# A change to a kernel

A Trainium2 kernel in raw Bass. Each change is traced through the code before it is run; then its result is given, and at the end why.

## The inputs

The reference program's inputs, by name, type and shape:

~~~text
x: float32 [8, 512, 256]
ctx_1024: float32 [8, 512, 256]
L0_attn_ln1_w: float32 [256]
L0_attn_ln1_b: float32 [256]
L0_attn_Wq: float32 [256, 256]
L0_attn_Wk: float32 [256, 256]
L0_attn_Wv: float32 [256, 256]
L0_attn_Wg: float32 [256, 256]
L0_attn_Wgk1: float32 [256, 16]
L0_attn_Wgk2: float32 [16, 256]
L0_attn_bgk2: float32 [256]
L0_attn_rms_w: float32 [64]
L0_attn_Wo: float32 [256, 256]
L0_attn_ln2_w: float32 [256]
L0_attn_ln2_b: float32 [256]
L0_attn_W1: float32 [256, 768]
L0_attn_b1: float32 [768]
L0_attn_W2: float32 [768, 256]
L0_attn_b2: float32 [256]
L0_xattn_wq_w: float32 [256, 256]
L0_xattn_wq_b: float32 [256]
L0_xattn_wk_w: float32 [256, 256]
L0_xattn_wk_b: float32 [256]
L0_xattn_wv_w: float32 [256, 256]
L0_xattn_wv_b: float32 [256]
L0_xattn_wo_w: float32 [256, 256]
L0_xattn_wo_b: float32 [256]
L0_ffn_gate_w: float32 [9, 256]
L0_ffn_dyn_gate_w: float32 [8, 128, 256]
L0_ffn_dyn_up_w: float32 [8, 128, 256]
L0_ffn_dyn_down_w: float32 [8, 256, 128]
L0_ffn_sh_gate_w: float32 [1, 512, 256]
L0_ffn_sh_up_w: float32 [1, 512, 256]
L0_ffn_sh_down_w: float32 [1, 256, 512]
L1_attn_norm_w: float32 [256]
L1_attn_in_proj_w: float32 [1288, 256]
L1_attn_conv_w: float32 [512, 4]
L1_attn_conv_b: float32 [512]
L1_attn_A_log: float32 [8]
L1_attn_D: float32 [8]
L1_attn_dt_bias: float32 [8]
L1_attn_out_proj_w: float32 [256, 512]
L1_xattn_T_field: float32 [32, 32, 16, 16]
L1_xattn_Wq_w: float32 [256, 256]
L1_xattn_Wq_b: float32 [256]
L1_xattn_Wo_w: float32 [256, 256]
L1_xattn_Wo_b: float32 [256]
L1_xattn_proj_w: float32 [24, 64]
L1_xattn_proj_b: float32 [24]
L1_xattn_geo_w: float32 [4]
L1_xattn_temperature: float32 []
L1_ffn_w_gate: int32 [768, 256]
L1_ffn_w_up: int32 [768, 256]
L1_ffn_w_down: int32 [256, 768]
~~~

## The kernel

This version passes the check below. Parts that the changes do not touch are left out, as marked.

~~~python
from contextlib import ExitStack
import concourse.bass as bass
from concourse import mybir
F32 = mybir.dt.float32
F32R = mybir.dt.float32r
I32 = mybir.dt.int32
U32 = mybir.dt.uint32
ALU = mybir.AluOpType
ACT = mybir.ActivationFunctionType
AX = mybir.AxisListType.X
PI = 3.141592653589793
TURN_HI = 6.28125
TURN_LO = 2 * PI - TURN_HI
ROUND = 12582912.0
P = 128
B, T, D = 8, 512, 256
NT = T // P
# ... lines 18 to 21 left out
NE, TOPK, CAP, TOP_P, JITTER = 8, 4, 640, 0.75, 0.1
SHF = 4
# ... lines 24 to 32 left out
def f3(v, c):
    return v.rearrange("p (c n) -> p c n", c=c)
# ... lines 35 to 38 left out
def times(v, n):
    return v.unsqueeze(1).to_broadcast([v.shape[0], n, v.shape[1]])
def counter():
    return iter(range(1, 1 << 20)).__next__
class Stage:
# ... lines 44 to 48 left out
    def sb(self, name, shape, dt=F32):
        return self.ctx.enter_context(self.nc.sbuf_tensor(f"{self.label}_{name}", [P] + shape, dt))
    def sem(self, name):
        if name not in self.sems:
            self.sems[name] = self.sems["keep"].enter_context(self.nc.semaphore(name))
        return self.sems[name]
# ... lines 55 to 61 left out
    def region(self, name):
        ring, i, _ = self.place[name]
        return self.rings[ring][i]
    def filling(self, name):
        return self.sem("psum_full_{}{}".format(*self.place[name]))
    def emptying(self, name):
        return self.sem("psum_free_{}{}".format(*self.place[name]))
    def full(self, name):
        return self.filling(name), self.place[name][2] + 1
    def emptied(self, name):
        return self.emptying(name), self.place[name][2] + 1
# ... lines 73 to 82 left out
def feature_major(st, name, w, col, rhs, tiles=2, m=P, kc=DC):
# ... lines 84 to 89 left out
def token_major(st, name, lhs, w, kc=DC, base=0):
# ... lines 91 to 98 left out
        self.st, self.s = st, s
# ... lines 100 to 108 left out
        nc, st, s = self.st.nc, self.st, self.s
# ... lines 110 to 127 left out
        nc, st, s = self.st.nc, self.st, self.s
# ... lines 129 to 137 left out
        nc, st, s = self.st.nc, self.st, self.s
# ... lines 139 to 152 left out
def copy_xT(st, act, name, xT, w=None, bias=None):
# ... lines 154 to 162 left out
def gla_layer(nc, A, K, psum, x_in, x_out, weights, SLOTS):
    with ExitStack() as ctx:
        st = Stage(nc, ctx, "gla", psum, K["sems"])
# ... lines 166 to 174 left out
            xT = Z["xT"] = st.sb(f"xT{s}", [DC, T])
# ... lines 176 to 195 left out
        with nc.Block() as block:
            @block.vector
            def _(dve):
                nth = counter()
                for s in SL:
                    nc.vector.memset(bufs[s]["Hs"][:], 0.0).then_inc(st.sem("zeroed"), 1)
                    dve.wait_ge(st.sem("zeroed"), nth())
                    nc.vector.memset(bufs[s]["ats"][:], 0.0).then_inc(st.sem("zeroed"), 1)
                    dve.wait_ge(st.sem("zeroed"), nth())
# ... lines 205 to 208 left out
        with nc.Fori(0, B // SLOTS) as turn:
            with nc.Block() as block:
# ... lines 211 to 295 left out
                def _(sp):
                    for s in SL:
                        sp.dma_start(bufs[s]["x"][:], tokens(x_in, turn * SLOTS + s)).then_inc(st.sem(f"x_in{s}"), 16)
# ... lines 299 to 303 left out
                def _(act):
# ... lines 305 to 309 left out
                    for s in SL:
# ... lines 311 to 326 left out
                        A_(Z["sg"], o[:], ACT.Silu).then_inc(st.emptying(f"g{s}"), 1)
# ... lines 328 to 361 left out
                def _(dve):
# ... lines 363 to 365 left out
                    for s in SL:
                        Z = bufs[s]
                        dve.wait_ge(st.sem(f"x_in{s}"), 16)
# ... lines 369 to 405 left out
                    for s in SL:
# ... lines 407 to 414 left out
                        V.tensor_copy(Z["eT"][:], f3(Z["E1"], 8)[:, :, P - 1]).then_inc(st.sem("dve_step"), 1)
                        dve.wait_ge(st.sem("dve_step"), nth())
                        V.tensor_tensor(f3(Z["kdec"], 8), Z["kp"][NSUB - 1], over(Z["eF"][:], P), ALU.mult).then_inc(
# ... lines 418 to 427 left out
                    for s in SL:
                        Z = bufs[s]
                        Hs, eT = Z["Hs"], Z["eT"]
                        def mask_scores(i):
# ... lines 432 to 436 left out
                            V.copy_predicated(Z["ats"][:, i % 2, :, :, :], causal,
                                              o[:, :, 0:D].rearrange("p r (c n) -> p r c n", c=DC)).then_inc(
# ... lines 439 to 455 left out
                    for s in SL:
                        Z = bufs[s]
                        dve.wait_ge(st.sem(f"o_sq{s}"), 1)
                        V.tensor_reduce(Z["orms"][:], f3(Z["osq"], 16), AX, ALU.add).then_inc(st.sem(f"o_ms{s}"), 1)
# ... lines 460 to 495 left out
                def _(pool):
                    nth = counter()
                    G = nc.gpsimd
                    for s in SL:
                        bufs[s]["norm"].gpsimd(pool, nth, K["neg_half"], 1e-5)
                    for s in SL:
                        Z = bufs[s]
                        pool.wait_ge(st.sem(f"x_in{s}"), 16)
                        G.tensor_tensor(Z["res"][:], Z["x"][:], times(K["b2"], NT), ALU.add).then_inc(
                            st.sem("pool_step"), 1)
                        pool.wait_ge(st.sem("pool_step"), nth())
                    for s in SL:
                        Z = bufs[s]
                        pool.wait_ge(st.sem(f"o_ms{s}"), 1)
                        G.tensor_scalar(Z["orms"][:], Z["orms"][:], 1.0 / 64, 1e-5, ALU.mult, ALU.add).then_inc(
                            st.sem("pool_step"), 1)
                        pool.wait_ge(st.sem("pool_step"), nth())
                        G.tensor_tensor(Z["orms"][:], Z["orms"][:], K["neg_half"][:], ALU.pow).then_inc(
                            st.sem(f"o_rms{s}"), 1)
                    for s in SL:
                        Z = bufs[s]
                        Z["norm"].gpsimd(pool, nth, K["neg_half"], 1e-5)
                        G.tensor_tensor(Z["res"][:], Z["res"][:], Z["x1"][:], ALU.add).then_inc(st.sem(f"res{s}"), 1)
# ... lines 519 to 521 left out
def xattn_layer(nc, A, K, psum, x_in, x_out, weights, SLOTS):
    with ExitStack() as ctx:
        st = Stage(nc, ctx, "xattn", psum, K["sems"], {"short": psum[0:REGIONS], "pv": [psum[REGIONS][:, 0, :]],
                                                       "rows": [psum[REGIONS][:, 1, :]]})
        ident = K["ident"]
        wq, wk, wv, wo = (weights[n] for n in ("xwq", "xwk", "xwv", "xwo"))
        XS, RING, STEPS, LEAD = 3, 5, 2 * NT, 16
        EL, QUADS = STEPS * XQ, B * XQ
        LAST = B * EL
        xs = [st.sb(f"x{i}", [NT, D]) for i in range(XS)]
        ctxTs = [st.sb(f"ctxT{i}", [DC, T]) for i in range(2)]
        xT = st.sb("xT", [DC, T])
# ... lines 534 to 586 left out
        with nc.Block() as block:
            @block.tensor
            def _(pe):
# ... lines 590 to 637 left out
                for u in steps:
# ... lines 639 to 649 left out
                    if (b := starts(u, XT)) is not None:
                        pe.wait_ge(st.sem(f"x_in{b % XS}"), 16 * (b // XS + 1))
                        transposes(st, pe, f"xT{b}", xs[b % XS], ident[:])
# ... lines 653 to 667 left out
            def _(sp):
                def load_x(b):
                    if b >= XS:
                        sp.wait_ge(st.sem("stored"), 16 * (b - XS + 1))
                    sp.dma_start(xs[b % XS][:], tokens(x_in, b)).then_inc(st.sem(f"x_in{b % XS}"), 16)
# ... lines 673 to 676 left out
                def stack(n):
# ... lines 678 to 683 left out
                    for dst, parts in ((qs, (qhi, qhi, qlo)), (ks, (khi, klo, khi))):
                        for r in range(2):
                            m = 16 * (2 * qd + r)
                            for k, src in enumerate(parts):
# ... lines 688 to 703 left out
                for u in steps:
# ... lines 705 to 708 left out
                    if (b := ends(u, OUT + 6)) is not None:
                        sp.wait_ge(st.sem("x_out"), b + 1)
                        sp.dma_start(tokens(x_out, b), xs[b % XS][:]).then_inc(st.sem("stored"), 16)
# ... lines 712 to 778 left out
            def _(dve):
# ... lines 780 to 812 left out
                for u in steps:
# ... lines 814 to 822 left out
                    if (b := ends(u, OUT)) is not None:
                        x = xs[b % XS]
# ... lines 825 to 831 left out
            def _(pool):
                nth = counter()
                for u in steps:
                    if (b := starts(u, XT)) is not None:
                        x = xs[b % XS]
                        pool.wait_ge(*st.full(f"xT{b}"))
                        nc.gpsimd.tensor_tensor(x[:], x[:], times(out_bias[:], NT), ALU.add).then_inc(
                            st.sem("biased"), 1)
                    if ends(u, OUT) is not None:
                        norm.gpsimd(pool, nth, K["neg_half"], 1e-5)
        st.zero_sems()
def moe_layer(nc, A, K, psum, x_in, x_out, weights, SLOTS):
    with ExitStack() as ctx:
        banks = [psum[REGIONS][:, i, :] for i in range(2)]
# ... lines 846 to 852 stand in the diff
        silu, h = st.sb("silu", [2, T]), [st.sb(f"h{i}", [SHF, T]) for i in range(2)]
        r, m = st.sb("rt", [24, NX, NE + 1]), st.sb("per_token", [13, NX])
        expert = r[:].rearrange("p i t e -> p (i t e)")
        xeT = [expert[:, i * 1280:i * 1280 + 1280].rearrange("p (c n) -> p c n", c=DC) for i in range(2)]
# ... lines 857 to 863 stand in the diff
        table, holds, ends = st.sb("table", [2, 3, P]), st.sb("holds", [2, CAP]), st.sb("ends", [2, 2])
        slot1, rank, spare = st.sb("slot1", [CAP]), st.sb("rank", [SP_]), st.sb("spare", [SP_])
# ... lines 866 to 872 stand in the diff
            @block.vector
            def _(dve):
                nth = counter()
                V = nc.vector
# ... lines 877 to 883 stand in the diff
            @block.gpsimd
            def _(pool):
                def line(out, pattern, base, by):
                    nc.gpsimd.iota(out, pattern=pattern, base=base, channel_multiplier=by,
                                   allow_small_or_imprecise_dtypes=True)
                line(rank8[:], [[-1, NE]], NE, 0)
                line(slot1[:], [[1, CAP]], 1, 0)
                line(rank[:], [[P, SP_]], 1, 1)
                line(spare[:], [[P, SP_]], B * T, 1)
                line(token_row[:], [[1, P]], 0, 0)
# ... lines 894 to 903 stand in the diff
                yield "xT", b, 0
# ... lines 905 to 942 stand in the diff
                if b:
                    yield "apply", b - 1, 0
        work = list(order())
        with nc.Block() as block:
            @block.tensor
            def _(pe):
                mm, tr = nc.tensor.matmul, nc.tensor.transpose
                logits = flat(psum[REGIONS][:, 0:1, :])
                for what, b, i in work:
                    if what == "xT":
                        pe.wait_ge(st.sem(f"x_in{b}"), 16)
                        transposes(st, pe, f"xT{b}", xs[:, b, :, :], ident[:])
                    elif what == "logits":
# ... lines 956 to 958 left out
                        for t in range(NT):
                            for c in range(DC):
                                last = mm(logits[:, 64 * b + 16 * t:64 * b + 16 * t + NE + 1],
# ... lines 962 to 964 left out
                    elif what in ("gate", "up"):
                        o = st.claim(f"gu{b}_{i}") if what == "gate" else st.region(f"gu{b}_{i}")
                        a, w = (0, wg) if what == "gate" else (1, wu)
                        for c in range(DC):
                            last = mm(o[:, a, :], w[:, c, (NE + i) * P:(NE + i) * P + P], xT[:, b, c, :],
                                      start=c == 0, stop=c == DC - 1)
                        if what == "up":
                            last.then_inc(st.filling(f"gu{b}_{i}"), 1)
                    elif what == "shared_down":
                        pe.wait_ge(*st.emptied(f"gu{b}_{SHF - 1}"))
                        o = flat(st.claim(f"down{b}")[:])
                        for t in range(NT):
                            for f in range(SHF):
                                last = mm(o[:, t * D:t * D + D], h[b % 2][:, f, t * P:t * P + P], wd[:, NE + f, :],
                                          start=f == 0, stop=f == SHF - 1)
                        last.then_inc(st.filling(f"down{b}"), 1)
                    elif what == "count":
                        pe.wait_ge(st.sem("masked"), 1)
                        o = st.claim("count", ring="bank")
                        for a, w in enumerate((tri, ones)):
# ... lines 985 to 987 left out
                    elif what == "turn":
                        pe.wait_ge(st.sem("weighed"), 1)
                        o = st.claim("table", ring="bank")
                        for g in range(2):
                            es = slice(EG * g, EG * g + EG)
# ... lines 993 to 997 left out
                        for g in range(2):
                            for a, v in enumerate((cum, reset)):
                                last = mm(o[:, 2 * g + a:2 * g + a + 1],
                                          v[0:1, EG * g:EG * g + EG, :].rearrange("p e t -> p (e t)"), ones[0:1, 0:1],
# ... lines 1002 to 1005 left out
                    elif what == "find":
                        if b == 0 and i == 0:
                            pe.wait_ge(st.sem("steps"), 1)
                        g, j = divmod(b, EG)
                        q = slice(32 * j, 32 * j + 32)
                        o = st.claim(f"find{b}_{i}", ring="bank")
                        mm(o[:, 0:3 * P], holds[q, g, i * P:i * P + P], table[q, g, :, :].rearrange("p a n -> p (a n)"),
                           start=True, stop=True).then_inc(st.filling(f"find{b}_{i}"), 1)
                    elif what == "turn_rows":
                        pe.wait_ge(st.sem(f"gathered{b % XE}"), 16 * SP_ * (b // XE + 1))
                        o = st.claim(f"xe{b}")
                        for c in range(DC):
                            for k in range(NT):
                                last = tr(o[:, c, k * P:k * P + P], xe[b % XE][:, k, c * P:c * P + P], ident[:])
                        last.then_inc(st.filling(f"xe{b}"), 1)
                        o = st.claim(f"xe_end{b}", ring="bank")
                        for c in range(DC):
                            last = tr(o[:, c * P:c * P + P], xe[b % XE][:, NT, c * P:c * P + P], ident[:])
                        last.then_inc(st.filling(f"xe_end{b}"), 1)
                    elif what == "hidden":
                        pe.wait_ge(*st.emptied(f"xe{b}"))
                        o = st.claim(f"gue{b}")
                        for a, w in enumerate((wg, wu)):
# ... lines 1029 to 1031 left out
                        last.then_inc(st.filling(f"gue{b}"), 1)
                        pe.wait_ge(*st.emptied(f"xe_end{b}"))
                        o = st.claim(f"gue_end{b}", ring="bank")
                        for a, w in enumerate((wg, wu)):
                            for c in range(DC):
                                last = mm(o[:, a * P:a * P + P], w[:, c, b * P:b * P + P], xeT[b % 2][:, c, T:CAP],
                                          start=c == 0, stop=c == DC - 1)
                        last.then_inc(st.filling(f"gue_end{b}"), 1)
                    elif what == "down":
                        pe.wait_ge(*st.emptied(f"gue{b}"))
                        o = flat(st.claim(f"ye{b}")[:])
                        for k in range(NT):
                            last = mm(o[:, k * D:k * D + D], he[b % 2][:, k * P:k * P + P], wd[:, b, :],
                                      start=True, stop=True)
                        last.then_inc(st.filling(f"ye{b}"), 1)
                        pe.wait_ge(*st.emptied(f"gue_end{b}"))
                        o = st.claim(f"ye_end{b}", ring="bank")
                        mm(o[:, 0:D], he[b % 2][:, T:CAP], wd[:, b, :], start=True, stop=True).then_inc(
                            st.filling(f"ye_end{b}"), 1)
            @block.sync
# ... lines 1052 to 1066 stand in the diff
                sp.wait_ge(st.sem("stored"), 16 * B)
            @block.scalar
            def _(act):
                A_ = nc.scalar.activation
                for what, b, i in work:
                    if what == "xT":
                        act.wait_ge(*st.full(f"xT{b}"))
                        A_(xT[:, b, :, :], st.region(f"xT{b}")[:], ACT.Copy).then_inc(st.emptying(f"xT{b}"), 1)
                    elif what == "up":
                        n = SHF * b + i
                        act.wait_ge(*st.full(f"gu{b}_{i}"))
                        if n >= 2:
                            act.wait_ge(*st.emptied("gu{}_{}".format(*divmod(n - 2, SHF))))
                        A_(silu[:, n % 2, :], st.region(f"gu{b}_{i}")[:, 0, :], ACT.Silu).then_inc(st.sem("silu"), 1)
                    elif what == "shared_down":
                        act.wait_ge(*st.full(f"down{b}"))
                        A_(xT[:, b, :, :], st.region(f"down{b}")[:], ACT.Copy).then_inc(st.emptying(f"down{b}"), 1)
                    elif what == "exp":
                        act.wait_ge(st.sem("expo"), b + 1)
                        v = r[:, 14:18, :, 0:NE].rearrange("p k t e -> p (k t) e") if b == 0 else r[:, 21, :, :]
                        A_(v, v, ACT.Exp).then_inc(st.sem("exped"), 1)
                    elif what == "find":
                        n = SP_ * b + i
                        act.wait_ge(*st.full(f"find{b}_{i}"))
                        if n >= 2:
                            act.wait_ge(*st.emptied("find{}_{}".format(*divmod(n - 2, SP_))))
                        A_(ranks[:, n % 2, :], st.region(f"find{b}_{i}")[:, 0:P], ACT.Copy).then_inc(st.sem("ranked"), 1)
                    elif what == "apply":
                        act.wait_ge(st.sem("shifts"), b + 1)
                        for t in range(NT):
                            last = A_(xs[:, b, t, :], xs[:, b, t, :], ACT.Identity, scale=norms[b % 2].rstd[:, t:t + 1],
                                      bias=shift[:, b % 2, t:t + 1])
# ... lines 1099 to 1106 stand in the diff
                        act.wait_ge(*st.full(f"xe_end{b}"))
                        A_(xeT[b % 2][:, :, T:CAP], f3(st.region(f"xe_end{b}")[:, 0:2 * P], DC), ACT.Copy).then_inc(
# ... lines 1109 to 1119 stand in the diff
                TT, TS, STT, RED = V.tensor_tensor, V.tensor_scalar, V.scalar_tensor_tensor, V.tensor_reduce
                nth = counter()
                def step(ins):
                    ins.then_inc(st.sem("dve_step"), 1)
                    dve.wait_ge(st.sem("dve_step"), nth())
                def tile(i):
                    return r[:, i, :, 0:NE]
                def spread(i, n=NE):
# ... lines 1128 to 1130 left out
                def routing():
# ... lines 1132 to 1134 left out
                    for k in range(TOPK):
                        step(RED(m[:, k, :], left, AX, ALU.max))
                        step(TT(work1, left, spread(k), ALU.is_equal))
                        step(TT(work1, work1, times(rank8[:], NX), ALU.mult))
# ... lines 1139 to 1159 left out
                    step(TT(m[:, 6:9, :], m[:, 6:9, :], m[:, 4:5, :].to_broadcast([P, 3, NX]), ALU.mult))
# ... lines 1161 to 1184 left out
                    within, total = (o[:, a * 256:a * 256 + 256].rearrange("p (t e) -> p e t", e=NE) for a in range(2))
# ... lines 1186 to 1194 left out
                    taken = r[:, TAKEN, :, 0:NE].rearrange("p t e -> p e t")
                    step(STT(taken, run[:], CAP + 0.5, mask[:].rearrange("p t e -> p e t"), ALU.is_le, ALU.mult))
# ... lines 1197 to 1201 left out
                    step(TT(r[:, OUT, :, :], r[:, OUT, :, :], spread(4, NE + 1), ALU.subtract))
# ... lines 1203 to 1209 left out
                    TT(weight[:, :, NE:NE + 1], r[:, OUT, :, NE:NE + 1], m[:, 4, :].unsqueeze(2), ALU.mult)
                    step(TT(tile(OUT), tile(RW), tile(TAKEN), ALU.mult))
                    TT(by_expert.rearrange("p (e t) -> p t e", e=NE), tile(OUT), spread(5), ALU.mult).then_inc(
# ... lines 1213 to 1233 left out
                for what, b, i in work:
                    if what == "logits" and b == B - 1:
                        dve.wait_ge(*st.full("logits"))
                        o = f3(st.region("logits")[:, 0:16 * NX], NX)
                        V.tensor_copy(r[:, 0, :, :], o[:, :, 0:NE + 1]).then_inc(st.emptying("logits"), 1)
# ... lines 1239 to 1241 left out
                    elif what == "up":
                        n = SHF * b + i
                        dve.wait_ge(st.sem("silu"), n + 1)
                        if b >= 2 and i == 0:
                            dve.wait_ge(*st.full(f"down{b - 2}"))
                        TT(h[b % 2][:, i, :], silu[:, n % 2, :], st.region(f"gu{b}_{i}")[:, 1, :], ALU.mult).then_inc(
                            st.emptying(f"gu{b}_{i}"), 1)
                    elif what == "begin":
                        dve.wait_ge(*st.emptied(f"down{b}"))
                        y = flat(xT[:, b, :, :]).rearrange("p (t d) -> p t d", t=NT)
                        for t in range(NT):
                            last = STT(xs[:, b, t, :], y[:, t, :], weight[:, NT * b + t, NE:NE + 1], xs[:, b, t, :],
                                       ALU.mult, ALU.add)
# ... lines 1255 to 1260 stand in the diff
                            accum_out=ids[:, b, i:i + 1])
                        STT(picked[:, 1, :], ranks[:, n % 2, :], rank[:, i:i + 1], o[:, P:2 * P], ALU.is_equal, ALU.mult,
                            accum_out=wslot[:, b, i:i + 1]).then_inc(st.emptying(f"find{b}_{i}"), 1)
                        dve.wait_ge(*st.emptied(f"find{b}_{i}"))
                    elif what == "gather":
                        V.tensor_copy(source[:, b, :], ids[:, b, :]).then_inc(st.sem("sources"), 1)
                        dve.wait_ge(st.sem("sources"), b + 1)
                        step(TT(ids[:, b, :], ids[:, b, :], spare[:], ALU.subtract))
# ... lines 1269 to 1283 stand in the diff
                            dve.wait_ge(st.sem("added"), 16 * SP_ * (b - 1))
                        o = flat(st.region(f"ye{b}")[:])
                        for k in range(NT):
                            last = TS(ye[b % 2][:, k, :], o[:, k * D:k * D + D], wslot[:, b, k:k + 1], None, ALU.mult)
                        last.then_inc(st.emptying(f"ye{b}"), 1)
                        dve.wait_ge(*st.full(f"ye_end{b}"))
# ... lines 1290 to 1296 stand in the diff
                    elif what == "apply":
                        norm = norms[b % 2]
                        dve.wait_ge(st.sem(f"rstd{b % 2}"), b // 2 + 1)
                        if b >= 2:
                            dve.wait_ge(st.sem("x_out"), b - 1)
                        STT(shift[:, b % 2, :], norm.mv[:, :, 0], -1.0, norm.rstd[:], ALU.mult, ALU.mult).then_inc(
                            st.sem("shifts"), 1)
            @block.gpsimd
            def _(pool):
                G = nc.gpsimd
                nth = counter()
                def gather(e):
# ... lines 1309 to 1327 stand in the diff
                        pool.wait_ge(*st.emptied(f"ye{b}"))
                        for k in range(SP_):
# ... lines 1330 to 1335 stand in the diff
                        norms[b % 2].gpsimd(pool, nth, K["neg_half"], 1e-5)
        st.zero_sems()
def mamba_layer(nc, A, K, psum, x_in, x_out, weights, SLOTS):
    with ExitStack() as ctx:
        st = Stage(nc, ctx, "mamba", psum, K["sems"])
        ident, tri, ones = K["ident"], K["tri"], K["ones"]
# ... lines 1342 to 1344 left out
        x, normed, xT = st.sb("x", [NT, D]), st.sb("normed", [NT, D]), st.sb("xT", [DC, T])
# ... lines 1346 to 1355 left out
        with nc.Block() as block:
# ... lines 1357 to 1365 left out
            def _(pool):
                nc.gpsimd.memset(sel8[:], 0.0).then_inc(st.sem("zeroed"), 1)
                pool.wait_ge(st.sem("zeroed"), 1)
# ... lines 1369 to 1374 left out
        with nc.Fori(0, B // SLOTS) as turn:
            with nc.Block() as block:
# ... lines 1377 to 1448 left out
                def _(sp):
                    sp.dma_start(x[:], tokens(x_in, turn)).then_inc(st.sem("x_in"), 16)
# ... lines 1451 to 1454 left out
                def _(act):
# ... lines 1456 to 1461 left out
                    for f in range(MF):
                        if f % 2 == 0:
                            act.wait_ge(*st.emptied(f"xs{f // 2}"))
# ... lines 1465 to 1469 left out
                    for i in range(2):
                        act.wait_ge(*st.full(f"z{i}"))
                        o = st.region(f"z{i}")
                        A_(zs[:, 2 * i:2 * i + 2, :], o[:], ACT.Silu).then_inc(st.emptying(f"z{i}"), 1)
                    for f in range(MF):
                        act.wait_ge(st.sem("conv_taps"), f + 1)
                        A_(xh[:, f, :], xh[:, f, :], ACT.Silu).then_inc(st.sem("conv_out"), 1)
# ... lines 1477 to 1488 left out
                def _(dve):
                    V = nc.vector
                    nth = counter()
                    dve.wait_ge(st.sem("x_in"), 16)
# ... lines 1493 to 1495 left out
                    V.tensor_tensor(f3(z_, NT), f3(o[:, 1, 0:NT * MH], NT), times(K["dt_bias"], NT), ALU.add).then_inc(
# ... lines 1497 to 1500 left out
                    for i in range(2):
                        dve.wait_ge(*st.full(f"xs{i}"))
                        o = st.region(f"xs{i}")
                        V.tensor_copy(xr[:, 2 * i:2 * i + 2, 4:T + 4], o[:]).then_inc(st.emptying(f"xs{i}"), 1)
# ... lines 1505 to 1507 left out
                    V.tensor_tensor(f3(dtA, NT), f3(dt, NT), times(a_neg[:], NT), ALU.mult).then_inc(st.sem("dtA"), 1)
# ... lines 1509 to 1527 left out
                    V.tensor_tensor(cbm[:], f3(o[:, 0, :], NT), times(tri[:], NT), ALU.mult).then_inc(
                        st.emptying("cb"), 1)
                    for i in range(2):
                        dve.wait_ge(*st.full(f"x_tok{i}"))
                        o = st.region(f"x_tok{i}")
                        for a in range(2):
                            t = 2 * i + a
                            last = V.tensor_tensor(f3(dtx[:, t, :], MH), f3(o[:, a, :], MH),
# ... lines 1536 to 1589 left out
                def _(pool):
                    G = nc.gpsimd
# ... lines 1592 to 1605 left out
def psi_layer(nc, A, K, psum, x_in, x_out, weights, SLOTS):
    with ExitStack() as ctx:
        st = Stage(nc, ctx, "psi", psum, K["sems"], {"short": psum[0:REGIONS], "pv": [psum[REGIONS][:, i, :]
                                                                                      for i in range(2)]})
# ... lines 1610 to 1612 left out
        xs = [st.sb(f"x{i}", [NT, D]) for i in range(XS)]
# ... lines 1614 to 1633 left out
        with nc.Block() as block:
            @block.vector
            def _(dve):
# ... lines 1637 to 1645 left out
                V.memset(proj[:], 0.0).then_inc(st.sem("zeroed"), 1)
# ... lines 1647 to 1656 left out
            def _(sp):
                sp.wait_ge(st.sem("zeroed"), 1)
# ... lines 1659 to 1707 left out
        with nc.Block() as block:
            @block.tensor
            def _(pe):
                mm, tr = nc.tensor.matmul, nc.tensor.transpose
                for what, b, i in work:
                    if what == "xT":
                        pe.wait_ge(st.sem(f"x_in{b % XS}"), 16 * (b // XS + 1))
# ... lines 1715 to 1774 left out
            def _(sp):
                def load_x(b):
                    if b >= XS:
                        sp.wait_ge(st.sem("stored"), 16 * (b - XS + 1))
                    sp.dma_start(xs[b % XS][:], tokens(x_in, b)).then_inc(st.sem(f"x_in{b % XS}"), 16)
# ... lines 1780 to 1797 left out
                for what, b, i in work:
# ... lines 1799 to 1802 left out
                    elif what == "norm":
                        sp.wait_ge(st.sem("x_out"), b + 1)
                        sp.dma_start(tokens(x_out, b), xs[b % XS][:]).then_inc(st.sem("stored"), 16)
# ... lines 1806 to 1994 left out
            def _(pool):
                G = nc.gpsimd
# ... lines 1997 to 2000 left out
                for what, b, i in work:
                    if what == "xT":
                        x = xs[b % XS]
                        pool.wait_ge(*st.full(f"xT{b}"))
                        G.tensor_tensor(x[:], x[:], times(K["pWo_b"], NT), ALU.add).then_inc(st.sem("biased"), 1)
                    elif what == "features" and i == 1:
                        pool.wait_ge(st.sem("n2"), b + 1)
                        step(G.tensor_scalar(n2[:, 1, :], n2[:, 0, :], 1e-6, None, ALU.add))
                        G.tensor_tensor(n2[:, 1, :], n2[:, 1, :], half, ALU.pow).then_inc(st.sem("norms"), 1)
# ... lines 2010 to 2012 left out
def ffn_layer(nc, A, K, psum, x_in, x_out, weights, SLOTS):
    with ExitStack() as ctx:
        st = Stage(nc, ctx, "ffn", psum, K["sems"])
# ... lines 2016 to 2032 left out
        with nc.Fori(0, B // SLOTS) as turn:
            with nc.Block() as block:
                @block.tensor
                def _(pe):
                    for s in SL:
                        pe.wait_ge(st.sem(f"x_in{s}"), 16)
                        transposes(st, pe, f"xT{s}", bufs[s]["x"], ident[:])
                    for s in SL:
                        pe.wait_ge(*st.emptied(f"xT{s}"))
                        for e in range(HF):
# ... lines 2043 to 2047 left out
                            last.then_inc(st.filling(f"gu{s}_{e}"), 1)
                    for s in SL:
                        pe.wait_ge(*st.emptied(f"gu{s}_{HF - 3}"))
                        pe.wait_ge(*st.emptied(f"gu{s}_{HF - 2}"))
                        pe.wait_ge(*st.emptied(f"gu{s}_{HF - 1}"))
                        token_major(st, f"down{s}", bufs[s]["h"], wide["w_down"], kc=HF)
                @block.sync
                def _(sp):
                    for s in SL:
                        sp.dma_start(bufs[s]["x"][:], tokens(x_in, turn * SLOTS + s)).then_inc(st.sem(f"x_in{s}"), 16)
# ... lines 2058 to 2062 left out
                def _(act):
                    for s in SL:
                        copy_xT(st, act, f"xT{s}", bufs[s]["xT"])
                    for s in SL:
                        for e in range(HF):
                            act.wait_ge(*st.full(f"gu{s}_{e}"))
                            o = st.region(f"gu{s}_{e}")
                            if e >= 2:
                                act.wait_ge(*st.emptied(f"gu{s}_{e - 2}"))
                            nc.scalar.activation(bufs[s]["silu"][:, e % 2, :], o[:, 0, :], ACT.Silu).then_inc(
                                st.sem(f"silu{s}"), 1)
                @block.vector
                def _(dve):
                    nth = counter()
                    for s in SL:
                        for e in range(HF):
                            dve.wait_ge(*st.full(f"gu{s}_{e}"))
                            o = st.region(f"gu{s}_{e}")
                            dve.wait_ge(st.sem(f"silu{s}"), e + 1)
                            nc.vector.tensor_tensor(bufs[s]["h"][:, e, :], bufs[s]["silu"][:, e % 2, :],
                                                    o[:, 1, :], ALU.mult).then_inc(st.emptying(f"gu{s}_{e}"), 1)
                    for s in SL:
                        Z = bufs[s]
                        dve.wait_ge(*st.full(f"down{s}"))
# ... lines 2087 to 2089 left out
                        dve.wait_ge(*st.emptied(f"down{s}"))
# ... lines 2091 to 2130 left out
def build(nc, A, out, run=6):
    with ExitStack() as ctx:
        def sb(name, shape, dt=F32):
            return ctx.enter_context(nc.sbuf_tensor(name, [P] + shape, dt))
# ... lines 2135 to 2139 left out
        cleared = ctx.enter_context(nc.semaphore("psum_cleared"))
# ... lines 2141 to 2166 left out
        with nc.Block() as block:
# ... lines 2168 to 2175 left out
            def _(pool):
# ... lines 2177 to 2181 left out
                G = nc.gpsimd
# ... lines 2183 to 2194 left out
            def _(dve):
                for r in range(REGIONS + 1):
                    nc.vector.memset(psum[r][:], 0.0).then_inc(cleared, 1)
                dve.wait_ge(cleared, REGIONS + 1)
# ... lines 2199 to 2247 left out
~~~

## The check

Each version is built for the chip and then run in the instruction-level simulator with its race detector on. The run must end, and the outputs must be finite and agree with the reference within bounds. A version can fail by a data race, a semaphore race, a deadlock, NaN or inf, wrong values, a read of memory that it has not written, or a refusal by the build. The simulator fills memory that was never written with NaN and refuses most reads of bytes that still belong to an earlier tile.

## Change 1, to the kernel above

~~~diff
--- before.py
+++ after.py
@@ -846,7 +846,7 @@
         st = Stage(nc, ctx, "moe", psum, K["sems"], {"short": psum[0:REGIONS], "bank": banks})
         ident, tri, ones = K["ident"], K["tri"], K["ones"]
         gate, wg, wu, wd = weights["gate"], weights["egate"], weights["eup"], weights["edown"]
-        NX, EG, SP_, XE = B * NT, 4, CAP // P, 3
+        NX, EG, SP_, XE = B * NT, 4, CAP // P, 6
         rows = x_in.rearrange("b t d -> (b t) d")
         sums = nc.dram_tensor("moe_sums", (B * T + CAP, D), F32, kind="Internal").ap()
         xs, xT = st.sb("x", [B, NT, D]), st.sb("xT", [B, DC, T])
@@ -857,7 +857,9 @@
         he = [expert[:, 2560 + i * CAP:2560 + i * CAP + CAP] for i in range(2)]
         ye = [expert[:, 3840 + i * 1280:3840 + i * 1280 + 1280].rearrange("p (k d) -> p k d", k=SP_) for i in range(2)]
         by_expert = r[:, 22, :, :].rearrange("p t e -> p (t e)")[:, 0:NE * NX]
-        xe = [st.sb(f"xe{i}", [SP_, D]) for i in range(XE)]
+        xe = [st.sb(f"xe{i}", [SP_, D])[:] for i in range(XE - 3)]
+        used = xT[:].rearrange("p b c n -> p (b c n)")
+        xe += [used[:, i * 1280:i * 1280 + 1280].rearrange("p (k d) -> p k d", k=SP_) for i in range(3)]
         rank8, reset = st.sb("rank8", [NE]), st.sb("reset", [NE, NX])
         run, cum = st.sb("run", [NE, NX]), st.sb("cum", [NE, NX])
         weight, mask = st.sb("weight", [NX, NE + 1]), st.sb("mask", [NX, NE])
@@ -866,7 +868,7 @@
         token_row, base_row = st.sb("token_row", [P]), st.sb("base_row", [P])
         ids, wslot = st.sb("ids", [NE, SP_]), st.sb("wslot", [NE, SP_])
         source, target = st.sb("source", [NE, SP_], U32), st.sb("target", [NE, SP_], U32)
-        picked, ranks = st.sb("picked", [2, P]), f3(expert[:, 0:2 * P], 2)
+        picked, ranks = st.sb("picked", [2, P]), f3(expert[:, 6400:6400 + 2 * P], 2)
         shift = st.sb("shift", [2, NT])
         norms = [Norm(st, s) for s in range(2)]
         with nc.Block() as block:
@@ -877,7 +879,7 @@
                 def step(ins):
                     ins.then_inc(st.sem("dve_step"), 1)
                     dve.wait_ge(st.sem("dve_step"), nth())
-                V.memset(ye[0], 0.0).then_inc(st.sem("zeroed"), 1)
+                V.memset(picked[:], 0.0)
                 step(V.memset(reset[:], 1.0))
                 V.memset(reset[:, :, 0:1], 0.0)
                 V.memset(weight[:], 0.0)
@@ -894,10 +896,7 @@
                 line(base_row[:], [[0, EG], [P, NX]], 0, 0)
             @block.sync
             def _(sp):
-                sp.wait_ge(st.sem("zeroed"), 1)
-                sp.dma_start(sums[B * T:, :].rearrange("(k p) d -> p k d", p=P), ye[0]).then_inc(st.sem("cleared"), 16)
                 weights.arrive(sp)
-                sp.wait_ge(st.sem("cleared"), 16)
         st.zero_sems()
         def order():
             for b in range(B):
@@ -905,38 +904,40 @@
                 if b:
                     yield "logits", b - 1, 0
             yield "logits", B - 1, 0
-            found = [(e, k) for e in range(NE) for k in range(SP_)]
+            turned = {18: 0, 19: 1, 20: 2, 21: 3, 23: 4, 24: 5, 25: 6, 26: 7}
             for u in range(B * SHF):
                 b, f = divmod(u, SHF)
-                finds = found[5 * (u - 16) // 2:5 * (u - 15) // 2] if u >= 16 else []
+                finds = [(u - 15, k) for k in range(SP_)] if 15 <= u < 15 + NE else []
+                if u in turned:
+                    yield "turn_rows", turned[u], 0
                 yield "gate", b, f
-                for n, (e, k) in enumerate(finds):
-                    if n == 1:
-                        yield "up", b, f
+                for e, k in finds[0:2]:
                     yield "find", e, k
-                    if k == SP_ - 1:
-                        yield "gather", e, 0
-                if not finds:
-                    yield "up", b, f
+                yield "up", b, f
+                for e, k in finds[2:4]:
+                    yield "find", e, k
+                if u in turned:
+                    yield "hidden", turned[u], 0
                 if f == 1 and b:
                     yield "shared_down", b - 1, 0
+                if u - 1 in turned:
+                    yield "down", turned[u - 1], 0
+                    yield "add", turned[u - 1], 0
+                for e, k in finds[4:]:
+                    yield "find", e, k
+                    yield "gather", e, 0
                 if u < 8:
                     yield "route", u, 0
                 yield from {7: [("exp", 0, 0)], 8: [("route", 8, 0)], 9: [("route", 9, 0)], 11: [("count", 0, 0)],
                             12: [("route", 10, 0)], 13: [("exp", 1, 0), ("route", 11, 0)],
                             14: [("turn", 0, 0), ("route", 12, 0)]}.get(u, [])
                 for a in range(B - 1):
-                    if u == max(14 + 2 * a, SHF * a + 7):
+                    if u == max(14 + a, SHF * a + 7):
                         yield "begin", a, 0
             yield "shared_down", B - 1, 0
-            yield "turn_rows", 0, 0
             yield "begin", B - 1, 0
-            for e in range(NE):
-                yield "hidden", e, 0
-                if e + 1 < NE:
-                    yield "turn_rows", e + 1, 0
-                yield "down", e, 0
-                yield "add", e, 0
+            for b in range(B):
+                yield "finish", b, 0
             for b in range(B + 1):
                 if b < B:
                     yield "measure", b, 0
@@ -1052,15 +1053,10 @@
             def _(sp):
                 for b in range(B):
                     sp.dma_start(xs[:, b, :, :], tokens(x_in, b)).then_inc(st.sem(f"x_in{b}"), 16)
-                for b in range(B):
-                    sp.wait_ge(st.sem("begun"), b + 1)
-                    sp.dma_start(sums[b * T:b * T + T, :].rearrange("(t p) d -> p t d", p=P), xs[:, b, :, :]).then_inc(
-                        st.sem("sums_out"), 16)
-                sp.wait_ge(st.sem("sums_out"), 16 * B)
-                sp.wait_ge(st.sem("added"), 16 * SP_ * NE)
-                for b in range(B):
-                    sp.dma_start(xs[:, b, :, :], sums[b * T:b * T + T, :].rearrange("(t p) d -> p t d", p=P)).then_inc(
-                        st.sem(f"x_in{b}"), 16)
+                zeros = picked[:].rearrange("p a n -> p (a n)")
+                for n in range((B * T + CAP) // T + 1):
+                    part = sums[n * T:min(n * T + T, B * T + CAP), :].rearrange("(t p) d -> p t d", p=P)
+                    sp.dma_start(part, times(zeros, part.shape[1])).then_inc(st.sem("zeroed"), 16)
                 for b in range(B):
                     sp.wait_ge(st.sem("x_out"), b + 1)
                     sp.dma_start(tokens(x_out, b), xs[:, b, :, :]).then_inc(st.sem("stored"), 16)
@@ -1099,8 +1095,6 @@
                         last.then_inc(st.sem("x_out"), 1)
                     elif what == "turn_rows":
                         act.wait_ge(*st.full(f"xe{b}"))
-                        if b == 0:
-                            act.wait_ge(*st.emptied(f"find{NE - 1}_{SP_ - 1}"))
                         if b >= 2:
                             act.wait_ge(*st.full(f"gue_end{b - 2}"))
                         A_(xeT[b % 2][:, :, 0:T], st.region(f"xe{b}")[:], ACT.Copy).then_inc(st.emptying(f"xe{b}"), 1)
@@ -1109,11 +1103,11 @@
                             st.emptying(f"xe_end{b}"), 1)
                     elif what == "hidden":
                         act.wait_ge(*st.full(f"gue{b}"))
-                        act.wait_ge(*st.emptied(f"gue{b - 1}" if b else f"gu{B - 1}_{SHF - 2}"))
-                        A_(silu[:, 0, :], st.region(f"gue{b}")[:, 0, :], ACT.Silu).then_inc(st.sem("silu"), 1)
+                        if b >= 2:
+                            act.wait_ge(*st.full(f"ye_end{b - 2}"))
+                        A_(he[b % 2][:, 0:T], st.region(f"gue{b}")[:, 0, :], ACT.Silu).then_inc(st.sem("silu_e"), 1)
                         act.wait_ge(*st.full(f"gue_end{b}"))
-                        act.wait_ge(*st.emptied(f"gue_end{b - 1}" if b else f"gu{B - 1}_{SHF - 1}"))
-                        A_(silu[:, 1, 0:P], st.region(f"gue_end{b}")[:, 0:P], ACT.Silu).then_inc(st.sem("silu"), 1)
+                        A_(he[b % 2][:, T:CAP], st.region(f"gue_end{b}")[:, 0:P], ACT.Silu).then_inc(st.sem("silu_e"), 1)
             @block.vector
             def _(dve):
                 V = nc.vector
@@ -1255,6 +1249,8 @@
                         last.then_inc(st.sem("begun"), 1)
                     elif what == "find":
                         n = SP_ * b + i
+                        if n == 0:
+                            dve.wait_ge(st.sem("zeroed"), 16 * 10)
                         dve.wait_ge(st.sem("ranked"), n + 1)
                         o = st.region(f"find{b}_{i}")
                         STT(picked[:, 0, :], ranks[:, n % 2, :], rank[:, i:i + 1], o[:, 2 * P:3 * P], ALU.is_equal, ALU.mult,
@@ -1269,15 +1265,12 @@
                         step(STT(ids[:, b, :], wslot[:, b, :], 0.0, ids[:, b, :], ALU.is_gt, ALU.mult))
                         TT(target[:, b, :], ids[:, b, :], spare[:], ALU.add).then_inc(st.sem("targets"), 1)
                     elif what == "hidden":
-                        n = SHF * B + 2 * b
-                        dve.wait_ge(st.sem("silu"), n + 1)
-                        if b >= 2:
-                            dve.wait_ge(*st.full(f"ye_end{b - 2}"))
-                        TT(he[b % 2][:, 0:T], silu[:, 0, :], st.region(f"gue{b}")[:, 1, :], ALU.mult).then_inc(
+                        dve.wait_ge(st.sem("silu_e"), 2 * b + 1)
+                        TT(he[b % 2][:, 0:T], he[b % 2][:, 0:T], st.region(f"gue{b}")[:, 1, :], ALU.mult).then_inc(
                             st.emptying(f"gue{b}"), 1)
-                        dve.wait_ge(st.sem("silu"), n + 2)
-                        TT(he[b % 2][:, T:CAP], silu[:, 1, 0:P], st.region(f"gue_end{b}")[:, P:2 * P], ALU.mult).then_inc(
-                            st.emptying(f"gue_end{b}"), 1)
+                        dve.wait_ge(st.sem("silu_e"), 2 * b + 2)
+                        TT(he[b % 2][:, T:CAP], he[b % 2][:, T:CAP], st.region(f"gue_end{b}")[:, P:2 * P],
+                           ALU.mult).then_inc(st.emptying(f"gue_end{b}"), 1)
                     elif what == "down":
                         dve.wait_ge(*st.full(f"ye{b}"))
                         if b >= 2:
@@ -1290,7 +1283,7 @@
                         TS(ye[b % 2][:, NT, :], st.region(f"ye_end{b}")[:, 0:D], wslot[:, b, NT:NT + 1], None,
                            ALU.mult).then_inc(st.emptying(f"ye_end{b}"), 1)
                     elif what == "measure":
-                        dve.wait_ge(st.sem(f"x_in{b}"), 32)
+                        dve.wait_ge(st.sem(f"finished{b}"), 16)
                         if b >= 2:
                             dve.wait_ge(st.sem("shifts"), b - 1)
                         norms[b % 2].moments(dve, nth, xs[:, b, :, :])
@@ -1309,19 +1302,19 @@
                     pool.wait_ge(st.sem("sources"), e + 1)
                     if e >= XE:
                         pool.wait_ge(*st.full(f"xe_end{e - XE}"))
+                    elif e >= XE - 3:
+                        pool.wait_ge(st.sem("begun"), e - 1)
                     for k in range(SP_):
                         G.indirect_dma_start(xe[e % XE][:, k, :], None, rows,
                                              bass.IndirectOffsetOnAxis(ap=source[:, e, k:k + 1], axis=0)).then_inc(
                                                  st.sem(f"gathered{e % XE}"), 16)
                 for what, b, i in work:
-                    if what == "gather" and b < XE:
+                    if what == "gather":
                         gather(b)
-                    elif what == "turn_rows" and b + XE < NE:
-                        gather(b + XE)
                     elif what == "add":
+                        pool.wait_ge(st.sem("targets"), b + 1)
                         if b == 0:
-                            pool.wait_ge(st.sem("targets"), NE)
-                            pool.wait_ge(st.sem("sums_out"), 16 * B)
+                            pool.wait_ge(st.sem("zeroed"), 16 * 10)
                         else:
                             pool.wait_ge(st.sem("added"), 16 * SP_ * b)
                         pool.wait_ge(*st.emptied(f"ye_end{b}"))
@@ -1330,6 +1323,11 @@
                             G.indirect_dma_start(sums, bass.IndirectOffsetOnAxis(ap=target[:, b, k:k + 1], axis=0),
                                                  ye[b % 2][:, k, :], None, compute_op=ALU.add).then_inc(
                                                      st.sem("added"), 16)
+                    elif what == "finish":
+                        pool.wait_ge(st.sem("added"), 16 * SP_ * NE)
+                        pool.wait_ge(st.sem("begun"), b + 1)
+                        G.dma_start(xs[:, b, :, :], sums[b * T:b * T + T, :].rearrange("(t p) d -> p t d", p=P),
+                                    accum_op=ALU.add).then_inc(st.sem(f"finished{b}"), 16)
                     elif what == "measure":
                         if b >= 2:
                             pool.wait_ge(st.sem("x_out"), b - 1)
~~~

### Trace

1. Hunks in order.
 - `XE` goes 3 to 6. `xe[3..5]` become views of `xT` at 0:1280, 1280:2560 and 2560:3840.
 - `ranks` moves from `expert[0:256]` to `expert[6400:6656]`.
 - The first block now clears `picked`, not `ye[0]`, and the `sums` tail DMA with its "cleared" waits goes.
 - `order()` interleaves finds, gathers, turn_rows, hidden, down and add with the shared expert, and adds "finish".
 - SP fills `sums` with zeros ("zeroed"). The copies of `xs` into and out of `sums` go.
 - ACT writes Silu straight into `he` on semaphore "silu_e".
 - DVE multiplies `he` in place, waits "zeroed" at find 0, and "measure" waits "finished".
 - Pool gathers in work order, waits "targets" per expert, and "finish" is an accumulating DMA into `xs`.

2. Zero source. `V.memset(picked[:], 0.0)` carries no increment; who orders it before SP reads it? The read sits in the next `nc.Block()`, after the first block ends and `st.zero_sems()`. Pool's `line(rank8[:], ...)` likewise has no increment shown and feeds DVE in the later block, so the block boundary is the crossing. The body of `zero_sems` is left out.

3. Zero counts. `B*T+CAP` = 4736 = 9*512+128, so `range(4736 // 512 + 1)` gives n = 0..9. n=0 covers rows 0:512 with t=4; n=9 covers 4608:4736 with t=1. Ten DMAs give 160, and both waits are `16 * 10`, the full total, so partial completions cannot satisfy them. Shapes are [128,4,256] against `times(zeros, 4)`. The step-0 dim is a source, which the Trainium skill allows in its DMA rules (a source may repeat). DVE waits 160 at n == 0 before overwriting `picked`; Pool waits 160 before add 0.

4. `xT` aliasing. Each batch takes 2*512 = 1024 elements of 8192. Slot 3 covers batches 0 and 1, slot 4 batches 1 and 2, slot 5 batches 2 and 3. `pool.wait_ge(st.sem("begun"), e - 1)` gives 2, 3, 4 for e = 3, 4, 5: exactly the batches whose "begin" has read `xT`. Could PE or ACT still touch them? "begin" waits `emptied(down{b})`, that ACT copy waits `full(down{b})`, and PE reached it after that batch's gates and logits; the Trainium skill's TensorE page says matmuls complete in program order. Nothing writes `xT[0..3]` afterwards. For e=6,7, slots 0 and 1 are own buffers, and the wait is `full(xe_end0)` or `full(xe_end1)`, after PE's transposes.

5. `ranks` move. `r` has 24*32*9 = 6912 elements, so 6656 is in bounds. `by_expert` is 6336:6592 and overlaps `ranks`. Does ACT write `ranks` while PE still reads it? ACT waits `full(find0_0)`; PE's find follows "turn", which reads `by_expert`, and waits "steps". `ye` stops at 6400, so no overlap there. Element 6624 on is tile 23; any use of it by the routing would lie in omitted lines, before the first find.

6. Removed wait on find7_4 in turn_rows. It protected the old `ranks` at 0:256 from `xeT[0]`. With the move it has no object. Routing's use of tiles 0..13 is still ordered before `xeT` and `he`: by u=18 ACT has waited `emptied(find0_0)` and later ones, which DVE reaches only after "route" 12 at u=14.

7. Order, run by hand.
 - u=15: find(0,*), gather 0.
 - u=18: turn_rows 0, gate, finds of 3, up, hidden 0, find(3,4), gather 3.
 - u=19: turn_rows 1, hidden 1, down 0, add 0, gather 4, begin 3.
 - u=21: turn_rows 3, hidden 3, shared_down 4, down 2, add 2, gather 6.
 - u=22: down 3, add 3, gather 7.
 - u=23: turn_rows 4, hidden 4. u=26: turn_rows 7, hidden 7, down 6. u=27: down 7, add 7.

 Gather 5 (u=20) needs begun 4, made at u=19. Gather 6 needs xe_end0 from u=18, gather 7 xe_end1 from u=19. Turn_rows b always follows gather b.

8. Deadlock over PSUM? Bank ring at u=19: xe_end1, find4_0 to find4_3, gue_end1, ye_end0, find4_4. find4_4 reuses gue_end1's bank, which DVE frees at hidden 1, earlier in work order. ye_end0 reuses find4_3's, also earlier. Short ring at u=18 to 19: xe0, gu, gue0, xe1, gu, gue1, ye0; each claim needs an earlier item's release. Between "gate" and "up" only finds occur, and ACT and DVE handle those first. Pool's add 2 before gather 6 needs down 2, which needs gathers 0..3 only. No cycle appears.

9. `he` reuse. ACT at hidden 2 waits `full(ye_end0)`, so PE has read `he[0]`; that down is at u=19, before hidden 2 at u=20. DVE waits "silu_e" 2b+1 and 2b+2: 1,2 for b=0 and 15,16 for b=7, two ACT increments per expert. PE waits `emptied(gue)` and `emptied(gue_end)`. In gue_end ACT and DVE share a bank; the silu_e wait separates them. "silu" now counts only 32 shared steps, matching n+1.

10. `xeT` reuse: turn_rows 2 waits gue_end0 (u=18), turn_rows 7 waits gue_end5 (u=24). Both are earlier.

11. Adds. Add b waits `added` 80*b, so increments from two adds never mix; DVE's reuse of `ye` waits 80*(b-1), reached before add b-1 is issued. `targets` b+1 is made at gather b, earlier. `gathered{b%6}` needs 80, and 160 for b=6,7.

12. Finish. `sums` starts at zero, takes the expert rows, then is accumulated onto `xs`, which holds x plus the shared expert after "begin". Values are the same sum. Could the accumulate meet another access? It waits `added` 640 and `begun` b+1, the last `xs` writer; DVE "measure" waits `finished{b}` 16. The Trainium skill puts accumulation on GpSimd's DMA only, and `G.dma_start(..., accum_op=ALU.add)` is issued there. The keyword is not shown elsewhere in the printed lines.

13. "begin" moved to u = max(14+a, 4a+7): 14, 15, 16, 19, 23, 27, 31. It needs shared_down a at u = 4a+5 and routing at u=13; both precede. The last begin follows shared_down 7.

14. Semaphores: twelve new names, two dropped; the total cannot be formed. No SBUF growth.

15. Weighing. No fault remains from the printed lines. The riskiest access is the gather into `xT`, closed by `pool.wait_ge(st.sem("begun"), e - 1)`. Residual doubt lies in the accumulating DMA's acceptance and the semaphore total. The forecast is a pass.

Verdict before the run: it passes the check (chance of passing: 84 in 100).

### Result

The version passed the check.

## Why change 1 passed

A near version deadlocked:

~~~text
DeadlockException: Deadlock detected!
simulate(): machine quiescent with 29 timeline(s) still parked — deadlock:
  Core 0: ACT waits for DVE, DVE waits for ACT.
  The program has branches, so an instruction said to be still to come may never run.
  Core 0: ACT is stuck at I-8276 (Activation, kernel.py:1102): psum_free_bank1 (Sem190) is 9 and must be >= 28. DVE I-8870 (TensorScalarPtr, kernel.py:1260) would 
~~~

From that version to this one:

~~~diff
--- before.py
+++ after.py
@@ -869,5 +869,5 @@
         ids, wslot = st.sb("ids", [NE, SP_]), st.sb("wslot", [NE, SP_])
         source, target = st.sb("source", [NE, SP_], U32), st.sb("target", [NE, SP_], U32)
-        picked, ranks = st.sb("picked", [2, P]), f3(expert[:, 0:2 * P], 2)
+        picked, ranks = st.sb("picked", [2, P]), f3(expert[:, 6400:6400 + 2 * P], 2)
         shift = st.sb("shift", [2, NT])
         norms = [Norm(st, s) for s in range(2)]
@@ -1096,6 +1096,4 @@
                     elif what == "turn_rows":
                         act.wait_ge(*st.full(f"xe{b}"))
-                        if b == 0:
-                            act.wait_ge(*st.emptied(f"find{NE - 1}_{SP_ - 1}"))
                         if b >= 2:
                             act.wait_ge(*st.full(f"gue_end{b - 2}"))
~~~

The place most likely to break is the handover between `ranks` and `xeT[0]`. In the passing kernel `ranks` was `expert[:, 0:2 * P]`, inside `xeT[0]` at 0:1280. ACT therefore waited `emptied(f"find{NE - 1}_{SP_ - 1}")`, that is `find7_4`, before its first `xeT` copy. That was harmless there, because `order()` yielded `"turn_rows", 0, 0` after every find.

The new `order()` yields `turn_rows` 0 at u=18 and `find7_4` at u=22. In the near version ACT stops at `turn_rows` 0 waiting for `find7_4` to be emptied. Only DVE empties it, after `dve.wait_ge(st.sem("ranked"), n + 1)`, and ACT itself makes "ranked" in finds that come later in its own program. The message agrees: "ACT waits for DVE, DVE waits for ACT", with `psum_free_bank1` at 9 and needing 28.

The deciding rule comes from the code: ACT and DVE each run `work` in order, so a wait on an item that needs the same engine's later work cannot be met. This version drops the wait, and it can because `ranks` sits at `expert[:, 6400:6400 + 2 * P]`. `xeT` ends at 2560, `he` at 3840 and `ye` at 6400, so none of them touches it. Dropping the wait with `ranks` left at 0 would let `xeT[0]` overwrite live ranks; that is not run.

The trace in hindsight. Step 6 decided it: the removed wait "protected the old `ranks` at 0:256 from `xeT[0]`", and after the move "it has no object". Step 5 supplied the bounds, recounted as 6912 elements, `ye` ending at 6400 and `ranks` ending at 6656. Steps 7 and 8 found no cycle. The trace did not add that the wait, if kept, would deadlock under the new order; the near run shows that. 

Step 2 rested on the block boundary and the left-out body of `zero_sems`; step 5 left the use of tile 23 to omitted routing. The pass settles for this checker the doubts of step 15, the accumulating DMA's acceptance and the semaphore total. It settles nothing about a chip.

To carry over. When a change interleaves work that used to run after a phase, check each wait on that phase's last item: if the waiting engine must still do work for that item, the wait deadlocks, and it may go only if the buffer it guarded no longer overlaps or its use is ordered in another way.
